# A change to a kernel

A Trainium2 kernel in raw Bass. Each change is traced through the code before it is run; then its result is given, and at the end why.

## The inputs

From the reference program:

~~~python
kernel_name = 'mk_prb_d1_jaxref_r4_2a484f'
_drawn_inputs = setup_inputs
def setup_inputs(seed: int=0):
    np.random.seed(seed)
    _w = jnp.asarray
    def _L0_attn_setup():
        import jax, jax.numpy as jnp
        import numpy as np
        N_HEADS = 16
        D_MODEL = 256
        SEQ_LEN = 512
        BATCH = 4
        key = jax.random.key(seed)
        k1, k2, k3 = jax.random.split(key, 3)
        std = 1.0 / np.sqrt(D_MODEL)
        x = jax.random.normal(k1, (BATCH, SEQ_LEN, D_MODEL), dtype=jnp.float32)
        w_qkv = std * jax.random.normal(k2, (D_MODEL, 3 * D_MODEL), dtype=jnp.float32)
        w_o = std * jax.random.normal(k3, (D_MODEL, D_MODEL), dtype=jnp.float32)
        return {'x': x, 'w_qkv': w_qkv, 'w_o': w_o}
    _L0_attn_in = _L0_attn_setup()
    def _L0_ffn_setup():
        import jax, jax.numpy as jnp
        import numpy as np
        B, T, C, E, K, CAP, H = (8, 512, 256, 8, 2, 1024, 1024)
        key = jax.random.key(seed)
        ks = jax.random.split(key, 6)
        s = 0.02
        return {'x': jax.random.normal(ks[0], (B, T, C), jnp.float32), 'rw1': s * jax.random.normal(ks[1], (C, H), jnp.float32), 'rb1': jnp.zeros((H,), jnp.float32), 'rw2': s * jax.random.normal(ks[2], (H, E), jnp.float32), 'rb2': jnp.zeros((E,), jnp.float32), 'ew1': s * jax.random.normal(ks[3], (E, C, H), jnp.float32), 'eb1': jnp.zeros((E, H), jnp.float32), 'ew2': s * jax.random.normal(ks[4], (E, H, C), jnp.float32), 'eb2': jnp.zeros((E, C), jnp.float32)}
    _L0_ffn_in = _L0_ffn_setup()
    _d = {'L0_attn_x': _L0_attn_in['x'], 'L0_attn_w_qkv': _L0_attn_in['w_qkv'], 'L0_attn_w_o': _L0_attn_in['w_o'], 'L0_ffn_rw1': _L0_ffn_in['rw1'], 'L0_ffn_rb1': _L0_ffn_in['rb1'], 'L0_ffn_rw2': _L0_ffn_in['rw2'], 'L0_ffn_rb2': _L0_ffn_in['rb2'], 'L0_ffn_ew1': _L0_ffn_in['ew1'], 'L0_ffn_eb1': _L0_ffn_in['eb1'], 'L0_ffn_ew2': _L0_ffn_in['ew2'], 'L0_ffn_eb2': _L0_ffn_in['eb2']}
    _x0 = _d['L0_attn_x']
    _d['L0_attn_x'] = jax.random.normal(jax.random.fold_in(jax.random.key(seed), 1), (8, 1024, 256), dtype=_x0.dtype)
    del _x0
    return _d
def setup_inputs(seed=0):
    import zlib
    import numpy as np
    out = dict(_drawn_inputs(seed))
    spreads = {'L0_ffn_rb1': (0.0, 0.1),
     'L0_ffn_rb2': (0.0, 0.1),
     'L0_ffn_eb1': (0.0, 0.423),
     'L0_ffn_eb2': (0.0, 0.1)}
    factors = {}
    for name, (base, spread) in spreads.items():
        noise = np.random.default_rng([zlib.crc32(name.encode()), seed]).standard_normal(out[name].shape)
        drawn = base * np.exp(spread * noise) if base else spread * noise
        out[name] = jnp.asarray(drawn.astype(out[name].dtype))
    for name, factor in factors.items():
        out[name] = (out[name] * factor).astype(out[name].dtype)
    return out
~~~

## The kernel

This version passes the check below. Parts that the changes do not touch are left out, as marked.

~~~python
import struct
from contextlib import ExitStack
import concourse.bass as bass
from concourse import mybir
F32 = mybir.dt.float32
F32R = mybir.dt.float32r
BF16 = mybir.dt.bfloat16
U32 = mybir.dt.uint32
I32 = mybir.dt.int32
ALU = mybir.AluOpType
ACT = mybir.ActivationFunctionType
AX = mybir.AxisListType.X
P = 128
BIG = 1.0e30
# ... lines 15 to 21 left out
def layer_kernel(nc, x, w_qkv, w_o, rw1, rb1, rw2, rb2, ew1, eb1, ew2, eb2, out):
    B, T, C = x.shape
    N = B * T
    H = rw1.shape[1]
# ... lines 26 to 30 left out
    BLK = 512
    TB = BLK // P
    HG = 4
    NG = NH // HG
    U = B * NG
    KT = T // P
    NT = len(TERMS_Q)
    KR = NT * DH
    ROW = 272
    TOKC, PVC = C, C + 4
    CH = 256
    PB = 4
    NB = N // BLK
    assert (C, H, E, T, B) == (256, 1024, 8, 1024, 8) and N // BLK == 2 * B
# ... lines 45 to 47 left out
    vhd = nc.dram_tensor("v_ones", (B, NG, P, KT, HG * 32), F32).ap()
    outf = out.rearrange("b t d -> (b t) d")
    ctx = ExitStack()
    with ctx:
        def sb(name, shape, dt=F32, stack=ctx):
            return stack.enter_context(nc.sbuf_tensor(name, shape, dt))
        def sem(name):
            return ctx.enter_context(nc.semaphore(name))
        ident = sb("ident", [P, P])
        causal = sb("causal", [P, 512], BF16)
        before = sb("before", [P, P], BF16)
# ... lines 59 to 64 left out
        qs = [sb(f"qs{i}", [P, 2, HG, 512], BF16) for i in range(2)]
        ks = [sb(f"ks{i}", [P, 2, HG, 512], BF16) for i in range(4)]
        wstage = sb("wstage", [P, 2048])
        mxA = [sb(f"mxA{i}", [P, HG, 4]) for i in range(2)]
        mxB = [sb(f"mxB{i}", [P, HG, 4, 2]) for i in range(2)]
        mxBr = sb("mxBr", [P, HG * 4])
        mparts = [sb(f"mparts{i}", [16, MROWS, P], BF16) for i in range(2)]
        banks = [ctx.enter_context(nc.psum_tensor(f"bank{i}", [P, 512], F32)) for i in range(8)]
# ... lines 73 to 90 left out
        fill = sb("fill", [P, 8, ROW], F32, p1)
        xn = [sb(f"xn{i}", [P, TB, ROW], F32, p1) for i in range(2)]
        xn += [fill[:, TB * i:TB * (i + 1), :] for i in range(2)]
# ... lines 94 to 107 left out
        slots = [sb(f"slot{i}", [P, 2 * TB], U32, p1) for i in range(PB)]
        p1.close()
        p2 = ctx
        vh = [sb(f"vh{i}", [P, KT, HG, 32], F32, p2) for i in range(2)]
        qs += [sb("qs2", [P, 2, HG, 512], BF16, p2)]
        w1h = sb("w1h", [P, 2048], F32R, p2)
        w1l = sb("w1l", [P, 2048], F32R, p2)
        pt = [sb(f"pt{i}", [P, HG, 512], F32, p2) for i in range(2)]
        qs += [sb("qs3", [P, 2, HG, 512], BF16, p2)]
        att = [sb(f"att{i}", [P, 512], F32, p2) for i in range(2)]
        attc = sb("attc", [P, KC, T], F32, p2)
        atth = sb("atth", [P, KC, T], F32R, p2)
        attl = sb("attl", [P, KC, T], F32R, p2)
        den = sb("den", [P, 512], F32, p2)
# ... lines 122 to 168 left out
        lt_done = sem("logit_parts_read")
# ... lines 170 to 172 left out
        p_read = sem("places_read")
# ... lines 174 to 186 left out
        mp_ready = sem("max_parts_ready")
        m_rows = [sem("max_rows_early"), sem("max_rows_late")]
        s2_ready = sem("s2_ready")
        exp_done = sem("exp_done")
        masked = sem("exps_masked")
        av_done = sem("av_done")
        den_ready = sem("den_ready")
# ... lines 194 to 198 left out
        f_act = sem("f_act")
        f_dve = sem("f_dve")
        dhi_done = sem("dispatched_hi_done")
        tok_done = sem("token_rows_copied")
        h_hi = sem("h_hi_done")
        h_split = sem("h_split")
        w1_ld, w2_ld = sem("w1_loaded"), sem("w2_loaded")
        w1_hi, w2_hi = sem("w1_hi"), sem("w2_hi")
        w1_split, w2_split = sem("w1_split"), sem("w2_split")
        eb_ready = sem("expert_bias_ready")
        eb2_ld = sem("eb2_loaded")
        xd_ready = [sem(f"xd_ready{i}") for i in range(2)]
        eo_ready = sem("expert_rows_ready")
        added = sem("rows_added")
        ringG = banks[0:4]
        bT = banks[4:6]
        bL, bR = banks[6], banks[7]
        ACT_M, DVE_M = (0, 1, 2, 3, 4, 5, 6, 7), ()
        GA, GD = len(ACT_M) + 2, len(DVE_M) + 4
        def g_end(g):
            if g < 8:
                return ("A", ACT_M.index(g)) if g in ACT_M else ("D", DVE_M.index(g))
            return ("A", len(ACT_M) + g - 8) if g < 10 else ("D", len(DVE_M) + g - 10)
        def g_value(n, g):
            if g < 0:
                n, g = n - 1, g + 14
            who, k = g_end(g)
            return (g_act, (n + 2) * GA + k + 1) if who == "A" else (g_dve, (n + 2) * GD + k + 1)
# ... lines 227 to 252 stand in the diff
        ADD = {uk: n for n, uk in enumerate(ADDS)}
        def add_done(n):
            return 16 + 16 * (n + 1)
        STEP2 = [(0, k) for k in range(4)] + [(1, k) for k in range(8)]
        STEP1 = [(q, 0) for q in range(4)] + [(4, 0), (4, 1), (5, 0), (6, 0), (7, 1), (7, 0), (6, 1), (5, 1)]
        NS = 12
        DIAG = [s for s, (c, kt) in enumerate(STEP2) if P * kt >= 512 * c]
        APART = 1000
        WORK = {"P": 4, "T": 4, "M": 1, "H": 12, "S": 24, "W": 12}
        def widths(slot):
            s, j = slot // HG, slot % HG
            qt, kc = STEP1[s]
# ... lines 265 to 271 stand in the diff
            parts = parts_of(u)
            total = sum(WORK[k[0]] for k in parts)
            own, others = [], []
            for slot in range(NS * HG):
                n2, n1, av = widths(slot)
                if u == U - 1:
                    n1 = 0
                own.append((n2 + n1 + 4 * av) / 256)
                vec = 0.5 + 2.9 * n1 / 256 + (4.5 if ATT0 <= slot < ATT0 + 4 or (u and ATT1 <= slot < ATT1 + 4) else 0)
# ... lines 281 to 287 stand in the diff
                        for slot, (o, w) in enumerate(zip(others, own))]
                if sum(fill) >= total:
                    break
                level += 0.02
            extra = sum(fill) - total
            for slot in reversed(range(NS * HG)):
                cut = min(extra, fill[slot], 1)
# ... lines 295 to 308 stand in the diff
                    done += n
                    room -= n
                    if done == WORK[parts[k][0]]:
                        ends[parts[k]] = slot
                        k, done = k + 1, 0
                slots.append(got)
            assert k == len(parts)
            return slots, ends
        SCHEDULE = [schedule(u) for u in range(U)]
        def slices(u, slot):
            return SCHEDULE[u][0][slot]
        def after(u, slot, kinds, lag):
            return [k for k, z in SCHEDULE[u][1].items() if k[0] in kinds and slot == z + lag]
        def unended(u, kinds, lag):
            return [k for k, z in SCHEDULE[u][1].items() if k[0] in kinds and NS * HG <= z + lag]
        def att_value(b, gg, c):
            return 4 * b + {(0, 0): 1, (0, 1): 2, (1, 0): 3, (1, 1): 4}[gg, c]
        EARLY = list(range(6, 14))
        def early_chunks(n, pair):
            return [6 * EARLY.index(n) + 2 * pair + i for i in range(2)] if n in EARLY else []
        def wq_given(k, s):
            w = wqs[:, k, :]
            if s < 2:
                return w.rearrange("p (g j s d) -> p s g d j", s=3, d=DH, j=HG)[:, s, :, :, :]
            return w.rearrange("p (h s d) -> p h s d", s=3, d=DH)[:, :, 2, :]
        def wq_part(w, k, s):
            w = w[:, k, C * s:C * (s + 1)]
            return w.rearrange("p (g d j) -> p g d j", d=DH, j=HG) if s < 2 else w.rearrange("p (h d) -> p h d", d=DH)
        block = ctx.enter_context(nc.Block())
        @block.sync
        def _(sp):
# ... lines 340 to 356 left out
            for a in range(E):
                sp.dma_start(disp[a * CAP:(a + 1) * CAP, :].rearrange("(n p) r -> p n r", p=P),
                             fill[:, :, :]).then_inc(s_fill, 16)
            def load_stack(dst, which, terms, b, g, ready):
                for t, part in enumerate(terms):
                    sp.dma_start(dst[DH * t:DH * (t + 1), :, :, :].rearrange("r c j t -> r c (j t)"),
                                 qkd[b, which, part, :, HG * DH * g:HG * DH * (g + 1), :]
                                 .rearrange("c (d j) t -> d c (j t)", d=DH)).then_inc(ready, 16)
            def load_v(b, g, buf):
                sp.dma_start(vh[buf][:, :, :, :], vhd[b, g, :, :, :]).then_inc(v_ready[buf], 16)
# ... lines 367 to 375 left out
            def store_max(u, h, g):
                sp.wait_ge(mp_ready, 1 + 2 * u + h + 1)
# ... lines 378 to 381 left out
            def loads(i, p):
                n = 2 * i + p
                sp.wait_ge(ln_done, n + 2)
                if n + 2 < NB:
# ... lines 386 to 388 left out
            def stores(i, p):
# ... lines 390 to 392 left out
                for g in range(NG):
                    sp.dma_start(vhd[i, g, :, TB * p:TB * (p + 1), :],
                                 vst[:, :, HG * g:HG * (g + 1), :].rearrange("p t j e -> p t (j e)")
# ... lines 396 to 400 left out
            for n in range(NB):
# ... lines 402 to 414 left out
                if n == NB - 2:
                    store_max(0, 0, 0)
            for k in range(4):
                sp.wait_ge(q_stored[k], 16 + 16 * NB)
            sp.wait_ge(v_stored, 16 + 16 * 4 * NB)
# ... lines 420 to 422 left out
            def pack(u, c):
# ... lines 424 to 428 left out
                for j in range(HG):
                    row = DH * (HG * (g % 2) + j)
                    sp.dma_start(attc[row:row + DH, g // 2, 512 * c:512 * (c + 1)], att[c][32 * j:32 * j + DH, :]
                                 ).then_inc(att_moved[c], 16)
            for u in range(U):
                b, g = u // NG, u % NG
                store_max(u, 1, g)
                if u + 1 < U:
                    sp.wait_ge(av_done, 2 + NS * u)
# ... lines 438 to 440 left out
                if u + 2 < U:
# ... lines 442 to 444 left out
                if u == 0:
                    for i in range(PB):
                        sp.wait_ge(scat[i], 16 + 128 * (NB // PB))
                    load_disp(0, 0)
                if 0 < u < U - 1:
                    s, v = f_end(chunk_use(u))
                    sp.wait_ge(s, v)
                if u + 1 < U:
                    load_disp(u + 1, (u + 1) % 2)
                if g == 0:
                    if u:
                        s, v = f_end(USE[(u - 1, "S1")])
# ... lines 457 to 466 left out
                if u + 1 < U:
# ... lines 468 to 471 left out
            pack(U - 1, 1)
# ... lines 473 to 475 left out
            for i in range(2):
                sp.wait_ge(v_ready[i], 16 * U // 2)
                sp.wait_ge(xd_ready[i], 16 * U // 2)
            sp.wait_ge(w2_ld, 16 * B)
            sp.wait_ge(m_rows[0], 16 * MROWS * (U + 1))
            for c in range(2):
                sp.wait_ge(att_moved[c], 64 * (U + 1))
        @block.gpsimd
        def _(pool):
            pool.sem_inc(split_done, 4)
            nc.gpsimd.memset(ident[:, :], 0.0)
# ... lines 487 to 498 left out
            nc.gpsimd.affine_select(out=ident[:, :], in_=ident[:, :], compare_op=ALU.not_equal, fill=1.0, base=0,
                                    pattern=[[-1, P]], channel_multiplier=1)
            nc.gpsimd.affine_select(out=causal[:, 512 - P:512], in_=causal[:, 512 - P:512], compare_op=ALU.is_ge,
                                    fill=-BIG, base=0, pattern=[[-1, P]], channel_multiplier=1)
            nc.gpsimd.affine_select(out=before[:, :], in_=before[:, :], compare_op=ALU.is_gt, fill=0.0, base=0,
                                    pattern=[[1, P]], channel_multiplier=-1)
            for j in range(4):
                nc.gpsimd.affine_select(out=sum4[:, :], in_=sum4[:, :], compare_op=ALU.not_equal, fill=1.0,
# ... lines 507 to 514 left out
            for a, (lo, hi) in zip((*scat, added), ((0, 16), (16, 32), (32, 48), (48, 64), (64, 128))):
                pool.dma_start(spare[lo:hi, 0:P], ident[lo:hi, :]).then_inc(a, 16)
            fi = fill[:, :, :].bitcast(I32)
            nc.gpsimd.memset(fill[:, :, :], 0.0).then_inc(c_fill, 1)
# ... lines 519 to 540 left out
            def scatter(n, k):
                p = n % PB
                for t in range(TB):
                    nc.gpsimd.indirect_dma_start(
                        out=disp, out_offset=bass.IndirectOffsetOnAxis(
                            ap=slots[p][:, TB * k + t:TB * k + t + 1], axis=0),
# ... lines 547 to 549 left out
            def low_w(e, i, hi_sem, done, wh, wl):
                pool.wait_ge(hi_sem, 4 * e + i + 1)
                q = slice(512 * i, 512 * (i + 1))
                nc.gpsimd.tensor_tensor(wl[:, q], wstage[:, q], wh[:, q].bitcast(F32), ALU.subtract).then_inc(done, 1)
            def mask(u, s):
                pool.wait_ge(exp_done, 2 + 48 * u + 4 * s + 4)
                settled()
                nc.gpsimd.affine_select(out=pt[s % 2][:, :, 0:P], in_=pt[s % 2][:, :, 0:P], compare_op=ALU.is_ge,
                                        fill=0.0, base=0, pattern=[[0, HG], [1, P]], channel_multiplier=-1
# ... lines 559 to 569 left out
            def part(u, k):
# ... lines 571 to 584 left out
                if k[0] == "W":
                    r = int(k[1])
                    s, v = f_end(USE[(u, k)])
                    pool.wait_ge(s, v)
                    settled()
                    add_wo((u - 1) // NG if u == U else u // NG - 1, r, add_done(ADD[(u, k)] - 1))
            for n in range(NB):
                if n + 2 < NB:
# ... lines 593 to 595 left out
                if n == NB - 1:
# ... lines 597 to 604 left out
            for u in range(U):
                b, g = u // NG, u % NG
                for slot in range(NS * HG):
                    if slot % HG == HG - 1 and slot // HG in DIAG:
                        mask(u, slot // HG)
# ... lines 610 to 618 left out
                    w = slot - SCHEDULE[u][1]["H3"] - 4
# ... lines 620 to 629 left out
            for r in range(4):
                if r == 2:
                    low_att(B - 1, 1, 1)
                part(U, f"W{r}")
            pool.wait_ge(added, add_done(len(ADDS) - 1))
        @block.scalar
        def _(act):
# ... lines 637 to 641 left out
            def high(k, n, q):
                act.wait_ge(xT_ready, n + 1)
                nc.scalar.activation(xTh[q][:, k, :], bT[k][:, :], ACT.Copy).then_inc(hi_done, 1)
# ... lines 645 to 657 left out
            for i in range(NB // PB):
                for p in range(PB):
# ... lines 660 to 664 left out
                    if n + 1 < NB:
# ... lines 666 to 673 left out
                    def first(k):
                        act.wait_ge(q_stored[k], 16 * (n + 1))
                        act.wait_ge(g_ready, 14 * n + 10 + k + 1)
                        nc.scalar.activation(qst[k][:, 0, :], ringG[(14 * p + 10 + k) % 4][:, :], ACT.Copy
                                             ).then_inc(b1_done, 1)
                    def second(k):
                        s, v = g_value(n, 10 + k)
                        act.wait_ge(s, v)
                        nc.scalar.activation(qst[k][:, 1, :], res[k][:, :], ACT.Copy).then_inc(b2_done, 1)
                    first(0)
                    first(1)
                    second(0)
                    second(1)
                    first(2)
                    first(3)
                    act.wait_ge(gap_ready, n + 1)
                    nc.scalar.activation(one["egap"][:, :], one["gap"][:, :], ACT.Exp).then_inc(e_done, 1)
                    if n == NB - 1:
                        act.wait_ge(g_ready, 14 * n + 8)
                        for w in range(4):
                            high_w(0, w, w1_ld, w1_hi, w1h)
                    second(2)
                    second(3)
            act.sem_inc(exp_done, 2)
            RS = 1.0 / float(C) ** 0.5
            def exps(u, s, j):
                c, kt = STEP2[s]
                nq = 512 * (c + 1) - max(P * kt, 512 * c)
# ... lines 702 to 708 stand in the diff
                                     ).then_inc(dhi_done, 1)
            def part(u, k):
                b = u // NG
                if k in ("P", "T"):
                    act.wait_ge(f_ready, f_full(u, k))
                    high_chunk(f_bank(u, k))
                if k[0] == "H":
                    r = int(k[1])
                    act.wait_ge(eb_ready, b + 1)
                    act.wait_ge(h_split, 4 * u + r + 1)
                    act.wait_ge(f_ready, f_full(u, k))
                    for m in range(2):
                        o = nc.scalar.activation(hf[r % 2][:, m, :], f_bank(u, k)[:, CH * m:CH * (m + 1)], ACT.Relu,
                                                 bias=ebias[:, 2 * r + m:2 * r + m + 1])
                    o.then_inc(f_act, 1)
                if k[0] == "W":
                    r = int(k[1])
                    n = [i for i, (v, kk) in enumerate(ADDS) if kk in (f"W{r}", f"W{(r + 2) % 4}") and i < ADD[(u, k)]]
                    act.wait_ge(added, add_done(n[-1]) if n else add_done(-1))
                    act.wait_ge(f_ready, f_full(u, k))
                    nc.scalar.activation(wob[r % 2][:, :, :], f_bank(u, k)[:, :].rearrange("p (t c) -> p t c", t=2),
                                         ACT.Copy).then_inc(f_act, 1)
            def high_att(b, gg, c, moved):
                act.wait_ge(att_moved[c], moved)
                q = slice(512 * c, 512 * (c + 1))
                nc.scalar.activation(atth[:, gg, q], attc[:, gg, q], ACT.Copy).then_inc(att_hi, 1)
            def high_h(u, k):
                r = int(k[1])
                s, v = f_end(USE[(u, k)])
                act.wait_ge(s, v)
                nc.scalar.activation(hh[:, 2 * r:2 * r + 2, :], hf[r % 2][:, :, :], ACT.Copy).then_inc(h_hi, 1)
            for u in range(U):
                b, g = u // NG, u % NG
                for slot in range(NS * HG):
                    exps(u, slot // HG, slot % HG)
# ... lines 744 to 747 left out
                    w = slot - SCHEDULE[u][1]["H3"] - 3
                    if g == NG - 1 and b + 1 < B and 0 <= w < 4:
                        if w == 0:
                            act.wait_ge(f_ready, f_full(u, "H3"))
                        high_w(b + 1, w, w1_ld, w1_hi, w1h)
                    w2_at = 32 if u == 0 else 4
                    if g == 0 and 0 <= slot - w2_at < 4:
                        if u == 0 and slot == w2_at:
                            act.wait_ge(v_stored, 16 + 64 * NB)
                            for k in range(4):
                                act.wait_ge(q_stored[k], 16 + 16 * NB)
# ... lines 759 to 769 left out
            for r in range(4):
                if r == 2:
                    high_att(B - 1, 1, 1, 64 + 64 * U)
                part(U, f"W{r}")
        @block.vector
        def _(dve):
# ... lines 776 to 782 left out
            dve.sem_inc(lt_done, 1)
            dve.sem_inc(p_read, 1)
            dve.sem_inc(s1_max, APART + 2)
            dve.sem_inc(att_done, 2)
            dve.sem_inc(mp_ready, 1)
            dve.sem_inc(den_ready, 3)
# ... lines 789 to 813 left out
            def low(k, n, q):
                dve.wait_ge(hi_done, 2 * n + k + 1)
                nc.vector.tensor_tensor(xTl[q][:, k, :], bT[k][:, :], xTh[q][:, k, :].bitcast(F32), ALU.subtract
# ... lines 817 to 845 left out
            def choice(n):
# ... lines 847 to 850 left out
                for k, (lg, top, f, oh) in enumerate((("lg", "top0", "f0", "oh0"), ("lg2", "top1", "f1", "oh1"))):
# ... lines 852 to 855 left out
                    link(nc.vector.tensor_reduce(one[top][:, :], S_[lg][:, :, :], AX, ALU.max))
                    link(nc.vector.tensor_tensor(S_["eq"][:, :, :], S_[lg][:, :, :], bc(one[top][:, :]), ALU.is_equal))
# ... lines 858 to 876 left out
            def positions(n):
                q = n % PB
                dve.wait_ge(p_ready, n + 1)
                pos = bR[:, 64:64 + TB * E].rearrange("p (t e) -> p t e", e=E)
                link(nc.vector.tensor_reduce(msum[:, :], m8[:, :, :].rearrange("p t e -> p e t"), AX, ALU.add))
                nc.vector.tensor_tensor(carry[:, :], carry[:, :], msum[:, :], ALU.add)
                nc.vector.tensor_scalar(S_["over"][:, :, :], pos, float(CAP), float(1 << 20), ALU.is_ge, ALU.mult)
                link(nc.vector.tensor_tensor(S_["place"][:, :, :], pos, S_["slotbase"][:, :, :], ALU.add))
                nc.vector.tensor_tensor(S_["cand"][:, :, :], S_["place"][:, :, :], S_["over"][:, :, :], ALU.add
                                        ).then_inc(p_read, 1)
                dve.wait_ge(p_read, n + 2)
                for k in range(2):
                    o = nc.vector.tensor_tensor(S_[f"sel{k}"][:, :, :], S_[f"oh{k}"][:, :, :], S_["cand"][:, :, :], ALU.mult)
                    if k == 1:
                        link(o)
                for k in range(2):
                    o = nc.vector.tensor_reduce(slotf[q][:, k, :], S_[f"sel{k}"][:, :, :], AX, ALU.add)
                link(o)
                nc.vector.tensor_copy(slots[q][:, :], slotf[q][:, :, :].rearrange("p k t -> p (k t)")
                                      ).then_inc(slot_ready, 1)
            def reduce(u, s, j, par, pair):
                qt, kc = STEP1[s]
                nk = 512 if kc < qt // 4 else P * (qt % 4 + 1)
                dve.wait_ge(s1_ready, 48 * u + 4 * s + j + 1)
                dst = mxA[par][:, j, qt:qt + 1] if qt < 4 else mxB[par][:, j, qt - 4, kc:kc + 1]
                bank = pair[j % 2][:, 0:nk]
                if kc == qt // 4:
                    dve.sem_inc(dve_passed, 1)
                    nc.vector.tensor_tensor_reduce(bank, bank, causal[:, 512 - nk:512], 1.0, LOWEST, ALU.add, ALU.max,
# ... lines 906 to 916 stand in the diff
                                               ).then_inc(mp_ready, 1)
            def late_max(u, par):
                dve.wait_ge(s1_max, APART + 2 + 48 * (u + 1))
                nc.vector.tensor_reduce(mxBr[:, :], mxB[par][:, :, :, :].rearrange("p j t k -> p (j t) k"), AX, ALU.max
                                        ).then_inc(mb_ready, 1)
            def early(n, pair):
                for i in early_chunks(n, pair):
                    reduce(0, i // HG, i % HG, 0, bT)
            for n in range(NB):
                if n:
                    rest(n - 1, 2)
                    rest(n - 1, 3)
                    weights(n - 1)
                if n + 1 < NB:
                    q, times = (n + 1) % PB, (n + 1) // PB
                    normalize(n + 1, (n + 1) % 2, q, 16 + 128 * times)
                if n:
                    positions(n - 1)
                early(n, 0)
                if n + 1 < NB:
                    for c in range(KC):
                        low(c, n + 1, (n + 1) % 2)
                if n + 2 < NB:
                    statistics(n + 2, n % 2, n // 2 + 2)
                early(n, 1)
                dve.wait_ge(l_ready, n + 1)
                nc.vector.tensor_copy(ltp[:, :], bL[:, :]).then_inc(lt_done, 1)
# ... lines 944 to 950 stand in the diff
            rest(NB - 1, 3)
            weights(NB - 1)
            positions(NB - 1)
            def attend(u, g, c, stage):
                D = 3 * (2 * u + c) + 3
                cells = den[:, :].rearrange("p (n r) -> p n r", r=32)
# ... lines 957 to 963 stand in the diff
                if stage == 2:
                    dve.wait_ge(den_ready, D + 2)
                    nc.vector.tensor_tensor(cells[:, :, 0:DH], cells[:, :, 0:DH],
                                            rsum[:, :].rearrange("p (n a) -> p n a", a=1).to_broadcast([P, 16, DH]),
                                            ALU.mult).then_inc(den_ready, 1)
                if stage == 3:
                    dve.wait_ge(den_ready, D + 3)
                    dve.wait_ge(att_moved[c], 64 + 64 * u)
                    nc.vector.transpose(att[c][:, :], den[:, :]).then_inc(att_done, 1)
            def chunk_rows(c):
                i, e = c % 2, c // NG
                dve.wait_ge(xd_ready[i], 16 * (c // 2 + 1))
                nc.vector.tensor_copy(tok[i][:, :], xd[i][:, :, TOKC].bitcast(U32))
                nc.vector.tensor_copy(wgt[i][:, :].rearrange("p (s a) -> p s a", a=1), xd[i][:, :, e + PVC:e + PVC + 1]
                                      ).then_inc(tok_done, 1)
            def low_chunk(bank):
                return nc.vector.tensor_tensor(dTl[:, :, :], bank[:, :].rearrange("p (k n) -> p k n", k=KC),
                                               dTh[:, :, :].bitcast(F32), ALU.subtract)
            def part(u, k):
                b, g = u // NG, u % NG
                if k in ("P", "T"):
                    c = u + 1 if k == "T" else 0
                    if c > 1:
                        dve.wait_ge(added, add_done(ADD[(c - 2, "S1")]))
                    chunk_rows(c)
# ... lines 989 to 995 stand in the diff
                        dve.wait_ge(added, add_done(ADD[(u - 1, k)]))
                    dve.wait_ge(eb2_ld, 16 * (b + 1))
                    dve.wait_ge(f_ready, f_full(u, k))
                    nc.vector.tensor_tensor(eo[r][:, :], f_bank(u, k)[:, 0:C], eb2b[:, :], ALU.add).then_inc(f_dve, 1)
                    s, v = f_end(USE[(u, k)])
                    dve.wait_ge(s, v)
                    nc.vector.tensor_scalar(eo[r][:, :], eo[r][:, :], wgt[u % 2][:, r:r + 1], None, ALU.mult
                                            ).then_inc(eo_ready, 1)
            for u in range(U):
                b, g = u // NG, u % NG
                for slot in range(NS * HG):
                    if g == 0 and slot == (30 if u == 0 else 0):
                        nc.vector.tensor_copy(ebias[:, :], biasT[:, b * MH:(b + 1) * MH]).then_inc(eb_ready, 1)
                        dve.wait_ge(eb_ready, b + 1)
                    if u + 1 < U:
                        reduce(u + 1, slot // HG, slot % HG, (u + 1) % 2, bS1)
                    for k in after(u, slot, "PTSM", 1):
                        part(u, k)
                    if ATT0 <= slot < ATT0 + 4:
                        attend(u, g, 0, slot - ATT0)
                    if u and ATT1 <= slot < ATT1 + 4:
                        attend(u - 1, (u - 1) % NG, 1, slot - ATT1)
                for k in unended(u, "PTS", 1):
                    part(u, k)
                if u + 1 < U:
                    dve.wait_ge(mt_ready, 2 * u + 2)
                    late_max(u + 1, (u + 1) % 2)
            for st in range(4):
                attend(U - 1, NG - 1, 1, st)
        @block.tensor
        def _(pe):
            mm = nc.tensor.matmul
            def pass3(dst, ah, al, bh, bl, t, first, last):
                a, b = ((ah, bh), (ah, bl), (al, bh))[t]
                return mm(dst, a, b, start=(first and t == 0), stop=(last and t == 2))
            def mm3(dst, ah, al, bh, bl, first, last):
                mm(dst, ah, bh, start=first, stop=False)
                mm(dst, ah, bl, start=False, stop=False)
                return mm(dst, al, bh, start=False, stop=last)
            def transposes(n, q):
                pe.wait_ge(ln_done, n + 2)
                for k in range(KC):
                    for t in range(TB):
                        o = nc.tensor.transpose(bT[k][:, P * t:P * (t + 1)], xn[q][:, t, P * k:P * (k + 1)], ident[:, :])
                o.then_inc(xT_ready, 1)
            def places(n):
                pe.wait_ge(m_ready, n + 1)
                pos = bR[:, 64:64 + TB * E]
                for t in range(TB):
                    d = pos[:, E * t:E * (t + 1)]
                    mm(d, before[:, :], m8[:, t, :], start=True, stop=False)
                    for tt in range(t):
                        mm(d, onesb[:, :], m8[:, tt, :], start=False, stop=False)
                    o = mm(d, onesb[:, :], carry[:, :], start=False, stop=True)
                o.then_inc(p_ready, 1)
            def s1_chunk(u, s, j, g, pair):
# ... lines 1052 to 1054 left out
                bank = pair[j % 2]
                o = mm(bank[:, 0:nk], qs[g][0:KR, qt // 4, j, P * (qt % 4):P * (qt % 4 + 1)], ks[g][0:KR, kc, j, 0:nk],
                       start=True, stop=True)
                o.then_inc(s1_ready, 1)
            def early(n, pair):
                for i in early_chunks(n, pair):
                    if i == 0:
                        pe.wait_ge(qk_ready[0], 192)
                    s1_chunk(0, i // HG, i % HG, 0, bT)
# ... lines 1064 to 1066 left out
            nc.tensor.transpose(bL[:, 0:9 * MH], brow[:, :], ident[0:9 * MH, 0:9 * MH]).then_inc(c_bias, 1)
            pe.wait_ge(rw1_lo, 1)
            pe.wait_ge(c_bias, 2)
            for i in range(NB // PB):
                for p in range(PB):
# ... lines 1072 to 1078 left out
                    for m in range(MH):
                        if m == 4:
                            early(n, 0)
                        dst = free(m)
                        for k in range(KC):
                            o = mm3(dst[:, :], rw1h[:, k, P * m:P * (m + 1)], rw1l[:, k, P * m:P * (m + 1)],
                                    xh[:, k, :], xl[:, k, :], k == 0, k == KC - 1)
                        o.then_inc(g_ready, 1)
                        if m == 1 and n:
                            places(n - 1)
                    if n + 1 < NB:
                        if n in EARLY:
                            pe.wait_ge(s1_max, APART + 2 + early_chunks(n, 0)[1] + 1)
                        transposes(n + 1, (p + 1) % PB)
                    pe.wait_ge(wq_lo, KC)
                    for h in range(2):
                        dst = free(8 + h)
                        for t in range(2):
                            ts = slice(P * (2 * h + t), P * (2 * h + t + 1))
                            for k in range(KC):
                                o = mm3(dst[:, C * t:C * (t + 1)], xh[:, k, ts], xl[:, k, ts],
                                        wqh[:, k, 2 * C:3 * C], wql[:, k, 2 * C:3 * C], k == 0, k == KC - 1)
                        o.then_inc(g_ready, 1)
                    if n in EARLY:
                        pe.wait_ge(lo_done, 2 * n + 4)
                        early(n, 1)
                    for g in (6, 7):
                        s, v = g_value(n, g)
                        pe.wait_ge(s, v)
                    pe.wait_ge(lt_done, n + 1)
                    for r in range(2):
                        for j in range(4):
                            o = mm(bL[32 * j:32 * j + 32, :], rw2p[:, 4 * r + j, :], hT[:, 4 * r + j, :],
                                   start=(r == 0), stop=(r == 1), tile_position=(0, 32 * j), skip_group_check=True)
                    o.then_inc(l_ready, 1)
                    early(n, 2)
# ... lines 1115 to 1121 stand in the diff
                        for c in range(KC):
                            o = mm3(dst[:, :], wqh[:, c, P * k:P * (k + 1)], wql[:, c, P * k:P * (k + 1)],
                                    xh[:, c, :], xl[:, c, :], c == 0, c == KC - 1)
                        o.then_inc(g_ready, 1)
                    qk_tile(0)
                    pe.wait_ge(lt_done, n + 2)
                    pe.wait_ge(p_read, n + 1)
                    for t in range(TB):
                        o = mm(bR[:, E * t:E * (t + 1)], ltp[:, P * t:P * (t + 1)], sum4[:, :], start=True, stop=True)
                    o.then_inc(s_ready, 1)
                    qk_tile(1)
                    qk_tile(2)
                    qk_tile(3)
            pe.sem_inc(av_done, 2)
            def s2_chunk(u, s, j, g):
# ... lines 1137 to 1144 stand in the diff
                o.then_inc(s2_ready, 1)
            def av_step(u, s, g):
                c, kt = STEP2[s]
                q0 = max(P * kt, 512 * c)
                nq = 512 * (c + 1) - q0
                if s in DIAG:
                    pe.wait_ge(masked, len(DIAG) * u + DIAG.index(s) + 1)
# ... lines 1152 to 1163 stand in the diff
                c, st = i // 2, i % 2
                return nc.tensor.transpose(dst[:, CH * c + P * st:CH * c + P * (st + 1)],
                                           xd[buf][:, st, P * c:P * (c + 1)], ident[:, :])
            def wo_pass(dst, r, i):
                t, gg, n = i // 6, i // 3 % 2, i % 3
                ts = slice(P * (2 * r + t), P * (2 * r + t + 1))
                return pass3(dst[:, C * t:C * (t + 1)], atth[:, gg, ts], attl[:, gg, ts], woh[:, gg, :], wol[:, gg, :],
# ... lines 1171 to 1187 stand in the diff
                            pe.wait_ge(w1_split, 4 * (b + 1))
                        s, v = f_end(chunk_use(u))
                        pe.wait_ge(s, v)
                    if k == "S0" and g == 0:
# ... lines 1192 to 1206 stand in the diff
                    elif k == "M0":
                        o = nc.tensor.transpose(dst[0:16, 0:P], mxA[(u + 1) % 2][:, :, :].rearrange("p j t -> p (j t)"),
                                                ident[:, :])
                    elif k == "M1":
                        o = nc.tensor.transpose(dst[0:16, 0:P], mxBr[:, :], ident[:, :])
                    elif k[0] == "H":
                        h, c, t = i // 6, i // 3 % 2, i % 3
                        m = 2 * r + h
                        w = slice(H * c + P * m, H * c + P * (m + 1))
                        o = pass3(dst[:, CH * h:CH * (h + 1)], w1h[:, w], w1l[:, w], dTh[:, c, :], dTl[:, c, :],
                                  t, c == 0, c == KC - 1)
                    elif k[0] == "S":
                        m, t = i // 3, i % 3
                        if k == "S0" and i % 6 == 0:
                            pe.wait_ge(h_split, 2 + 4 * u + m // 2 + 1)
                        ss = slice(P * r, P * (r + 1))
                        w = slice(C * m, C * (m + 1))
                        o = pass3(dst[:, 0:C], hh[:, m, ss], hl[:, m, ss], w2h[:, w], w2l[:, w], t, m == 0, m == MH - 1)
                    else:
                        o = wo_pass(dst, r, i)
                if hi == WORK[k[0]]:
                    o.then_inc(mt_ready if k[0] == "M" else f_ready, 1)
            pe.wait_ge(g_act, (NB + 2) * GA)
            pe.wait_ge(g_dve, (NB + 2) * GD)
            for u in range(U):
                b, g = u // NG, u % NG
                g1 = (u + 1) % NG
                if u + 1 < U:
                    pe.wait_ge(qk_ready[g1], 192 * ((u + 1) // NG + 1))
                pe.wait_ge(v_ready[g % 2], 16 * (2 * b + g // 2 + 1))
                pe.wait_ge(m_rows[0], 16 * MROWS * (u + 2))
                for slot in range(NS * HG):
                    s, j = slot // HG, slot % HG
                    if slot == 4 * HG:
                        pe.wait_ge(m_rows[1], 16 * MROWS * (u + 2))
                    s2_chunk(u, s, j, g)
                    if u + 1 < U:
                        s1_chunk(u + 1, s, j, g1, bS1)
                    if u == 0 and slot == 0:
                        places(NB - 1)
                    if j == 3 and s > 0:
                        av_step(u, s - 1, g)
                    if slot == 1 and u:
                        av_step(u - 1, NS - 1, (u - 1) % NG)
                    for k, lo, hi in slices(u, slot):
                        part(u, k, lo, hi)
            av_step(U - 1, NS - 1, NG - 1)
            for r in range(4):
                part(U, f"W{r}", 0, WORK["W"])
_INS = ['L0_attn_x', 'L0_attn_w_qkv', 'L0_attn_w_o', 'L0_ffn_rw1', 'L0_ffn_rb1', 'L0_ffn_rw2', 'L0_ffn_rb2',
        'L0_ffn_ew1', 'L0_ffn_eb1', 'L0_ffn_ew2', 'L0_ffn_eb2']
_OUTS = [((8, 1024, 256), 'float32')]
def kernel(**inputs):
# ... lines 1260 to 1274 left out
    got = tuple(r.results[0][f"out_{i}_dram"] for i in range(len(_OUTS)))
    return got[0]
~~~

## The check

Each version is built for the chip and then run in the instruction-level simulator with its race detector on. The run must end, and the outputs must be finite and agree with the reference within bounds. A version can fail by a data race, a semaphore race, a deadlock, NaN or inf, wrong values, a read of memory that it has not written, or a refusal by the build. The simulator fills memory that was never written with NaN and refuses most reads of bytes that still belong to an earlier tile.

## Change 1, to the kernel above

~~~diff
--- before.py
+++ after.py
@@ -227,26 +227,31 @@
         WO_AT = [["W0"], ["W1", "W2"], ["W3"], []]
         def parts_of(u):
             b, g = u // NG, u % NG
-            first = ["P"] if u == 0 else []
             wo = WO_AT[g] if b else []
             nxt = ["T"] if u + 1 < U else []
-            return first + ["H0", "H1", "H2", "H3"] + wo + ["S0"] + nxt + ["S1"]
+            top = ["M0"] if u + 1 < U else []
+            if u == 0:
+                return ["M1", "M0", "P", "H0", "H1", "H2", "H3", "S0", "T", "S1"]
+            return ["H0", "M1", "H1", "H2", "H3"] + top + wo + ["S0"] + nxt + ["S1"]
         USES = [(u, k) for u in range(U) for k in parts_of(u)] + [(U, f"W{r}") for r in range(4)]
         USE = {uk: n for n, uk in enumerate(USES)}
         def by_act(k):
             return k[0] in "HW"
         def f_end(n):
-            mine = by_act(USES[n][1])
-            count = sum(by_act(k) == mine for _, k in USES[:n + 1])
+            u, k = USES[n]
+            if k[0] == "M":
+                return mp_ready, 1 + 2 * u + (1 if k == "M1" else 2) + 1
+            mine = by_act(k)
+            count = sum(by_act(kk) == mine and kk[0] != "M" for _, kk in USES[:n + 1])
             return (f_act, count) if mine else (f_dve, count)
         def f_full(u, k):
-            return USE[(u, k)] + 1
+            return sum(kk[0] != "M" for _, kk in USES[:USE[(u, k)] + 1])
         def chunk_use(u):
             return USE[(u - 1, "T")] if u else USE[(0, "P")]
         ringF = banks[6:8]
         bS1 = banks[0:2]
-        bS2 = banks[2:4]
-        bAV = banks[4:6]
+        bS2 = banks[2:5]
+        bAV = banks[5]
         def f_bank(u, k):
             return ringF[USE[(u, k)] % 2]
         ADDS = [uk for uk in USES if uk[1][0] in "SW"]
@@ -265,7 +270,6 @@
             n2 = [512 * (c_ + 1) - max(P * k_, 512 * c_) for c_, k_ in STEP2]
             return n2[s], 512 if kc < qt // 4 else P * (qt % 4 + 1), n2[s - 1] if s and j == HG - 1 else 0
         ATT0, ATT1 = 20, 4
-        M_AT = {"M1": 1, "M0": 25}
         FFN0 = 35
         def plan(u):
             g = u % NG
@@ -281,7 +285,7 @@
                 others.append(max(vec, 0.8 + 2.2 * n2 / 256))
             first = FFN0 if u == 0 else 0
             if u == 0:
-                total -= WORK["P"]
+                total -= WORK["P"] + 2 * WORK["M"]
             level = 0.0
             while True:
                 fill = [max(0, round(max(o, level) - w)) if slot >= first else 0
@@ -295,14 +299,15 @@
                 fill[slot] -= cut
                 extra -= cut
             if u == 0:
+                fill[1] += WORK["M"]
+                fill[25] += WORK["M"]
                 fill[FFN0 - 2] += WORK["P"]
             return parts, fill
         def schedule(u):
             parts, fill = plan(u)
-            m_at = {k: a for k, a in M_AT.items() if k == "M1" or u + 1 < U}
-            slots, ends, k, done = [], dict(m_at), 0, 0
+            slots, ends, k, done = [], {}, 0, 0
             for slot, room in enumerate(fill):
-                got = [(m, 0, 1) for m, a in m_at.items() if a == slot]
+                got = []
                 while room and k < len(parts):
                     n = min(room, WORK[parts[k][0]] - done)
                     got.append((parts[k], done, done + n))
@@ -702,7 +707,7 @@
                 if j == 0:
                     act.wait_ge(av_done, NS * u + s + 1)
                 act.wait_ge(s2_ready, 48 * u + 4 * s + j + 1)
-                nc.scalar.activation(pt[s % 2][:, j, 0:nq], bS2[j % 2][:, 0:nq], ACT.Exp, scale=RS
+                nc.scalar.activation(pt[s % 2][:, j, 0:nq], bS2[(4 * s + j) % 3][:, 0:nq], ACT.Exp, scale=RS
                                      ).then_inc(exp_done, 1)
             def high_chunk(bank):
                 nc.scalar.activation(dTh[:, :, :], bank[:, :].rearrange("p (k n) -> p k n", k=KC), ACT.Copy
@@ -906,11 +911,11 @@
                                                    accum_out=dst).then_inc(s1_max, 1)
                 else:
                     nc.vector.tensor_reduce(dst, bank, AX, ALU.max).then_inc(s1_max, 1)
-            def max_parts(u, h):
+            def max_parts(u, h, bank):
                 M = 2 * u + h
                 dve.wait_ge(mt_ready, M + 1)
                 dve.wait_ge(m_rows[h], 16 * MROWS * (u + 1))
-                top = bAV[0][0:16, 0:P]
+                top = bank[0:16, 0:P]
                 nc.vector.tensor_scalar(mparts[h][:, 0, :], top, -1.0, None, ALU.mult).then_inc(mp_step, 1)
                 dve.wait_ge(mp_step, M + 1)
                 nc.vector.scalar_tensor_tensor(mparts[h][:, 1, :], top, -1.0, mparts[h][:, 0, :], ALU.mult, ALU.subtract
@@ -944,7 +949,7 @@
                 early(n, 2)
                 if n == NB - 2:
                     late_max(0, 0)
-                    max_parts(0, 0)
+                    max_parts(0, 0, bT[0])
                 rest(n, 0)
                 choice(n)
             rest(NB - 1, 2)
@@ -957,7 +962,7 @@
                 if stage == 0:
                     dve.wait_ge(av_done, 2 + NS * u + (4 if c == 0 else 12))
                     dve.wait_ge(att_done, 2 * u + c + 2)
-                    nc.vector.transpose(den[:, :], bAV[c][:, :]).then_inc(den_ready, 1)
+                    nc.vector.transpose(den[:, :], bAV[:, :]).then_inc(den_ready, 1)
                 if stage == 1:
                     dve.wait_ge(den_ready, D + 1)
                     nc.vector.reciprocal(rsum[:, :], cells[:, :, DH]).then_inc(den_ready, 1)
@@ -989,7 +994,7 @@
                     dve.wait_ge(dhi_done, c + 1)
                     low_chunk(f_bank(u, k)).then_inc(f_dve, 1)
                 if k[0] == "M":
-                    max_parts(u if k == "M1" else u + 1, k == "M1")
+                    max_parts(u if k == "M1" else u + 1, k == "M1", f_bank(u, k))
                 if k[0] == "S":
                     r = int(k[1])
                     if u:
@@ -1115,7 +1120,7 @@
                     if n == NB - 2:
                         pe.wait_ge(lo_done, 2 * n + 4)
                         pe.wait_ge(s1_max, APART + 2 + NS * HG)
-                        nc.tensor.transpose(bAV[0][0:16, 0:P], mxA[0][:, :, :].rearrange("p j t -> p (j t)"), ident[:, :]
+                        nc.tensor.transpose(bT[0][0:16, 0:P], mxA[0][:, :, :].rearrange("p j t -> p (j t)"), ident[:, :]
                                             ).then_inc(mt_ready, 1)
                     def qk_tile(k):
                         dst = free(10 + k)
@@ -1137,8 +1142,9 @@
                 c, kt = STEP2[s]
                 q0 = max(P * kt, 512 * c)
                 nq = 512 * (c + 1) - q0
-                pe.wait_ge(exp_done, 48 * u + 4 * s + j + 1)
-                bank = bS2[j % 2]
+                if u or s or j:
+                    pe.wait_ge(exp_done, 48 * u + 4 * s + j)
+                bank = bS2[(4 * s + j) % 3]
                 o = mm(bank[:, 0:nq], ks[g][0:KR + MROWS, kt // 4, j, P * (kt % 4):P * (kt % 4 + 1)],
                        qs[g][0:KR + MROWS, c, j, q0 - 512 * c:512],
                        start=True, stop=True)
@@ -1152,12 +1158,9 @@
                 else:
                     pe.wait_ge(exp_done, 2 + 48 * u + 4 * s + 4)
                 if kt == 0:
-                    if c == 0:
-                        pe.wait_ge(mp_ready, 1 + 2 * u + 2)
-                    else:
-                        pe.wait_ge(den_ready, 6 * u + 1)
+                    pe.wait_ge(den_ready, 6 * u + 1 if c == 0 else 6 * u + 4)
                 for j in range(HG):
-                    o = mm(bAV[c][32 * j:32 * j + 32, q0 - 512 * c:512], vh[g % 2][:, kt, j, :], pt[s % 2][:, j, 0:nq],
+                    o = mm(bAV[32 * j:32 * j + 32, q0 - 512 * c:512], vh[g % 2][:, kt, j, :], pt[s % 2][:, j, 0:nq],
                            start=(kt == 0), stop=True, tile_position=(0, 32 * j), skip_group_check=True)
                 o.then_inc(av_done, 1)
             def chunk_transpose(dst, buf, i):
@@ -1171,17 +1174,15 @@
                              n, gg == 0, gg == KC - 1)
             def part(u, k, lo, hi):
                 b, g = u // NG, u % NG
-                dst = bAV[0] if k[0] == "M" else f_bank(u, k)
+                dst = f_bank(u, k)
                 r = int(k[1]) if len(k) > 1 else 0
                 if lo == 0:
                     if k in ("P", "T"):
                         c = u + 1 if k == "T" else 0
                         pe.wait_ge(xd_ready[c % 2], 16 * (c // 2 + 1))
                     if k == "M1":
-                        pe.wait_ge(mp_ready, 1 + 2 * u + 1)
                         pe.wait_ge(mb_ready, u + 1)
                     if k == "M0":
-                        pe.wait_ge(den_ready, 6 * u + 4)
                         pe.wait_ge(s1_max, APART + 2 + 48 * (u + 1) + 16)
                     if k == "H0":
                         if g == 0:
@@ -1192,15 +1193,14 @@
                         pe.wait_ge(w2_split, 4 * (b + 1))
                     if k in ("W0", "W2"):
                         pe.wait_ge(att_split, att_value((u - 1) // NG if u == U else b - 1, 1, r // 2))
-                    if k[0] != "M":
-                        n = USE[(u, k)]
-                        if n >= 2:
-                            s, v = f_end(n - 2)
-                            pe.wait_ge(s, v)
-                        elif n == 0:
-                            pe.wait_ge(lt_done, NB + 1)
-                        else:
-                            pe.wait_ge(p_read, NB + 1)
+                    n = USE[(u, k)]
+                    if n >= 2:
+                        s, v = f_end(n - 2)
+                        pe.wait_ge(s, v)
+                    elif n == 0:
+                        pe.wait_ge(lt_done, NB + 1)
+                    else:
+                        pe.wait_ge(p_read, NB + 1)
                 for i in range(lo, hi):
                     if k in ("P", "T"):
                         o = chunk_transpose(dst, (u + 1) % 2 if k == "T" else 0, i)
~~~

### Trace

1. The hunks in order.
 - Parts: `M1` and `M0` enter `parts_of`. `f_end` maps them to `mp_ready`, `f_full` skips them. `bS2` becomes banks 2-4 and `bAV` bank 5 alone.
 - `M_AT` is removed. `plan`/`schedule` place M by fill, with fixed slots 1 and 25 only for u = 0.
 - `exps`: bank `(4*s+j)%3`.
 - `max_parts` takes a bank: `bT[0]` early, `f_bank` later.
 - `attend` reads the single `bAV`.
 - PE early transpose goes to `bT[0]` (bank 4, as before).
 - `s2_chunk`: wait lowered by one, three banks.
 - `av_step`: new `den_ready` waits, one bank.
 - `part`: M writes ring banks 6/7. Its own `mp_ready`/`den_ready` waits go, and the ring wait applies to it.

2. S2 ring. Chunk i = 48u+4s+j uses bank i%3, continuous over u because 48 is a multiple of 3. `exp_done` starts at 2 and gains one per chunk, so `48*u+4*s+j` means chunks 0..i-3 are done. That is the last user of the bank. For i = 0 there is no wait, and bank 2's ringG readers are covered by `pe.wait_ge(g_act, (NB + 2) * GA)` and the `g_dve` wait. Closed.

3. Does chunk 2 overwrite bank 4 while early `max_parts(0, 0, bT[0])` reads it? PE waits `m_rows[0]` at `16*MROWS*2` before u = 0. `store_max(0,0,0)` waits `mp_ready >= 2`, which `max_parts(0,0)` raises. The earlier bT readers are covered by the PE waits on `lo_done` 2*14+4 = 32 and `s1_max` APART+2+48. Closed by those waits; they cover bank 5 as well.

4. One AV bank. `den_ready` starts at 3; `attend(u,c)` stage 0 brings it to 6u+3c+4. For c = 0 the previous reader is attend(u-1,1), value 6u+1, which is the wait. For c = 1 it is attend(u,0), value 6u+4, which is the wait. For progress: PE blocks at slot 7 on DVE's slot 4, whose `av_done` comes from slot 1. PE blocks at slot 23 on DVE's slot 20, whose `av_done` comes from slot 19. No cycle. `start=(kt == 0)` covers all 512 columns in each quadrant. The Trainium skill's PSUM page gives the bank × written quadrants as what a first matmul clears, so the four j do not disturb each other.

5. Ring values for M. M1(u) runs `max_parts(u,1)` and reaches `mp_ready` 2u+3; `f_end` gives 1+2u+1+1, equal. M0(u) runs `max_parts(u+1,0)` and reaches 2u+4; `f_end` gives 1+2u+2+1, equal. `mt_ready` stays 2u+2 and 2u+3. `f_full` and the `f_dve` count both omit M. First trips: n = 0 (M1) waits `lt_done` NB+1, n = 1 (M0) waits `p_read` NB+1, and P (n = 2) waits `mp_ready` 3. Closed.

6. `unended(u, "PTS", 1)` omits M. S0, at least, follows both M parts, so neither ends in slot 47. Closed.

7. M0 previously sat at slot 25. Its remaining wait is `s1_max >= APART + 2 + 48*(u+1) + 16`, so DVE must have reduced chunks 0..15 of unit u+1. PE issues chunk s of u+1 in slot s, just before that slot's slices. Can M0 now land before slot 15?

8. Position of M0 for u ≥ 1: H0 12, M1 1, H1-H3 36, so M0 is work unit 50. The fill is `round(max(o, level) - w)`. For 0 < u < U-1, from `widths`, giving w for j = 0..2, w for j = 3, then o:
 - s0: 2.5, 2.5, 5.2
 - s1: 2.5, 10.5, 7.9 (ATT1 adds 4.5)
 - s2: 2.5, 8.5, 4.85
 - s3: 2.5, 6.5, 6.3
 - s4: 4, 6, 6.3
 - s5: 2.5, 10.5, 6.45
 - s6, s7, s8: 4, 12, 6.3
 - s9: 3.5, 11.5, 6.3
 - s10: 2.5, 8.5, 4.85
 - s11: 1.5, 5.5, 3.4

9. Level 0: row sums 12+15+6+12+6+12+6+6+6+9+6+6 = 102. Total without W is 48+2+48+4 = 102, so level stays 0. Cumulative: 12 after slot 3, 27 after 6, 33 after 10, 45 after 14, 47, 49, 51 after 16, 17, 18. Unit 50 is in slot 18, which is safe.

10. One extra 12 (g = 0 or 2, b ≥ 1): total 114. Just above level 5, s2 and s10 go to 3 per slot and s11 to 4, so the sum is 102+3+3+6 = 114. Cumulative 12, 27, 36, 48 after slot 14; slot 15 adds 0 and slot 16 reaches 50. M0 is in slot 16, safe by one slot.

11. g = 1, b ≥ 1 has W1 and W2, total 126; the first such unit is u = 5. Up to level 5.98 the sum stays 114: s0 gives 3.48→3, s2 3.48→3, s11 4.48→4, slot 47 0.48→0. At exactly 6.0, half-even ties would give s0 +4, s2 +3, s10 +3, hence 124, still short. At about 6.02 s11 adds 3 and slot 47 adds 1: 128 ≥ 126. Floating error in adding 0.02 only decides whether 128 comes at about 6.00 or 6.02; the early fills are the same. The two extra units are cut from the last slots by `reversed(range(NS * HG))`.

12. Early fills at that level: slots 0-3 take 4 each (16). Slots 4-6 take 5 each (31), slot 7 takes 0. Slots 8-10 take 4 each (43), slot 11 takes 0. Slot 12 takes 4 (47) and slot 13 takes 4 (51). Unit 49, the end of H3, and unit 50, M0, are both in slot 13.

13. At u = 5, slot 13, PE has issued chunks 0..13 of u = 6, so `s1_max` can reach at most APART+2+288+14. M0 waits for APART+2+288+16. Chunks 14 and 15 come from `s1_chunk` in PE slots 14 and 15, behind the blocked wait in the same stream. DVE stops in `reduce` at chunk 14 on `s1_ready`. No other printed instruction raises `s1_max`, so the cycle closes on every schedule.

14. Does something fail before u = 5? For u = 0 the fixed additions put M1 in slot 1, M0 in slot 25 and P in slot 33. In units 1-3, total 102, M0 is in slot 18. Unit 4 puts it in slot 16. M1 at u ≥ 1 waits `mb_ready` u+1, raised at DVE's end of u-1, which needs `mt_ready` 2u from M1(u-1) and no later PE slot. Steps 2-6 leave the bank and semaphore accesses ordered.

15. Weighing: the bank rotation, the single AV bank and the ring accounting close. The certain fault is the floating placement of M0, which reaches slot 13 at u = 5 while its wait needs slot 15's score chunk. The forecast is that PE and DVE wait on each other for ever, with no earlier fault found.

Verdict before the run: it deadlocks (chance of passing: 4 in 100).

### Result

The version deadlocked.

~~~text
DeadlockException: Deadlock detected!
simulate(): machine quiescent with 6 timeline(s) still parked — deadlock:
  Core 0: PE waits for DVE, DVE waits for PE.
  Core 0: PE is stuck at I-21329 (EventSemaphore, just before kernel.py:1208): s1_max (Sem161) is 1304 and must be >= 1306. DVE I-31929 (ISA, kernel.py:910) would add 1, but comes 2 instructions after I-12065, where DVE is stuck; 1233 more instructions would add to it.
  Core 0: DVE is stuck at I-12065 (EventSemaphore, just before kernel.py:910): s1_ready (Sem160) is 302 and must be >= 303. PE I-21336 (Matmult, kernel.py:1061) would add 1, but comes 4 instructions after I-21329, where PE is stuck; 1233 more instructions would add to it.
  Core 0: PL is stuck at I-2454 (EventSemaphore, just before kernel.py:562): exp_done (Sem169) is 256 and must be >= 258. ACT I-5499 (Activation, kernel.py:710) would add 1, but ACT is stuck at it; 1281 more instructions would add to it.
  Core 0: SP is stuck at I-565 (EventSemaphore, just before kernel.py:436): att_done (Sem173) is 12 and must be >= 13. DVE I-12104 (StreamTranspose, kernel.py:977) would add 1, but comes 30 instructions after I-12065, where DVE is stuck; 53 more instructions would add to it.
  Core 0: ACT is stuck at I-5499 (Activation, kernel.py:710): s2_ready (Sem168) is 254 and must be >= 255. PE I-21334 (Matmult, kernel.py:1148) would add 1, but comes 3 instructions after I-21329, where PE is stuck; 1281 more instructions would add to it.
~~~

## Trying a fix

Steps 12 and 13 found it: PE's unmet wait, `s1_max` 1304 against 1306, is unit 5's `M0` asking for 16 reductions after 14; DVE's `s1_ready` 302 against 303 is the missing chunk 14. Placing `top` after `wo` moves `M0` past slot 15.

~~~diff
--- before.py
+++ after.py
@@ -233,5 +233,5 @@
             if u == 0:
                 return ["M1", "M0", "P", "H0", "H1", "H2", "H3", "S0", "T", "S1"]
-            return ["H0", "M1", "H1", "H2", "H3"] + top + wo + ["S0"] + nxt + ["S1"]
+            return ["H0", "M1", "H1", "H2", "H3"] + wo + top + ["S0"] + nxt + ["S1"]
         USES = [(u, k) for u in range(U) for k in parts_of(u)] + [(U, f"W{r}") for r in range(4)]
         USE = {uk: n for n, uk in enumerate(USES)}
~~~

With `W1` and `W2` ahead, `M0` becomes work unit 74, in slot 24; with one W it is unit 62, in slot 21; without W it stays in slot 18. All follow chunk 15. The new risk is `S0` waiting for the last W only one unit after it: those W end in slots 22 and 21, and `S0` starts in 24 and 22. With a likely ACT lag of one slot this holds. Later units remain untested. Chance of passing: 85 in 100.

The patched version passed the check.

The passing run confirms that ordering `wo` before `top` cures the cycle, with `M0`'s wait on `s1_max` unchanged. The ring waits follow the new order of uses: unit 5's `W1`, for example, now waits for `H2` instead of `H3`. It shows no fault behind it; it was not run on a chip. "Without W it stays in slot 18" omits u = 0, whose `M0` is fixed in slot 25. ACT's lag rested on left-out lines. The patch gives up only `M0` preceding the W parts. `schedule` still enforces no floor; one there would also serve (untested).

## Why change 1 failed

The rule comes from the code: a wait must not precede, in its own queue, the instruction its increment depends on. Before the change, `"M0": 25` in `M_AT` kept the wait behind that `s1_chunk` whatever the load. The semaphores would block a chip in the same way, so a run there would hang (not run).

The trace in hindsight. Steps 10 to 13 decided it: the cumulative fills 16, 31, 43, 47 and 51 at slots 3, 6, 10, 12 and 13 hold on a recount. In step 13, "No other printed instruction raises `s1_max`" passes over `dve.sem_inc(s1_max, APART + 2)`, which is already in its count, so the conclusion stands. In step 14, "no later PE slot" is false of the slots after M1(u-1): `late_max` also waits for all 48 reductions of unit u, and the last of their chunks is issued in PE's slot 47 of u-1. That slot still precedes M1(u) in PE's queue, so its conclusion stands. Step 14's finding that earlier units run through is borne out up to the stop. The patched version keeps the bank and semaphore lines of steps 2 to 6, and its pass does not contradict them.

To carry over. When work with a producer wait moves from a fixed slot into a computed schedule, compute its slot for every unit type, the heaviest load included, and compare it with the slot in which the same queue issues what the wait depends on.
